# A change to a kernel

A Trainium2 kernel in raw Bass. Each change is traced through the code before it is run; then its result is given, and at the end why.

## The inputs

From the reference program:

~~~python
kernel_name = 'mk_perceiver_d2_seqx_r8_5f9300'
~~~

The reference program's inputs, by name, type and shape:

~~~text
x: float32 [2, 128, 256]
ctx_2048: float32 [2, 2048, 256]
L0_xattn_Wq: float32 [256, 256]
L0_xattn_Wk: float32 [256, 256]
L0_xattn_Wv: float32 [256, 256]
L0_attn_w_q: float32 [256, 2048]
L0_attn_b_q: float32 [2048]
L0_attn_w_k: float32 [256, 2048]
L0_attn_b_k: float32 [2048]
L0_attn_w_v: float32 [256, 2048]
L0_attn_b_v: float32 [2048]
L0_attn_w_o: float32 [2048, 256]
L0_attn_b_o: float32 [256]
L0_ffn_w1: float32 [682, 256]
L0_ffn_w3: float32 [682, 256]
L0_ffn_w2: float32 [256, 682]
L1_xattn_decay: float32 []
L1_xattn_W_in: float32 [256, 256]
L1_xattn_b_in: float32 [256]
L1_xattn_W_out: float32 [256, 256]
L1_xattn_b_out: float32 [256]
L1_xattn_gamma: float32 [256]
L1_xattn_beta: float32 [256]
L1_attn_W_mem: float32 [256, 288]
L1_attn_conv_k: float32 [4, 1, 288]
L1_attn_W_q: float32 [256, 512]
L1_attn_theta: float32 [1, 1, 32, 8, 8]
L1_attn_decay_slopes: float32 [28]
L1_attn_anchor_slopes: float32 [4]
L1_attn_score_scale: float32 [32]
L1_attn_W_re: float32 [32, 8, 48]
L1_attn_W_im: float32 [32, 8, 48]
L1_attn_norm_scale: float32 [1, 1, 32, 8]
L1_attn_W_out: float32 [768, 256]
L1_ffn_gate_w: float32 [16, 256]
L1_ffn_expert_gate_up: float32 [16, 352, 256]
L1_ffn_expert_down: float32 [16, 256, 176]
L1_ffn_shared_gate_up: float32 [1408, 256]
L1_ffn_shared_down: float32 [256, 704]
L1_ffn_shared_gate_vec: float32 [1, 256]
~~~

## The kernel

This version passes the check below. Parts that the changes do not touch are left out, as marked.

~~~python
from contextlib import ExitStack
import math
import concourse.bass as bass
from concourse import mybir
F32 = mybir.dt.float32
F16 = mybir.dt.float16
F32R = mybir.dt.float32r
U32 = mybir.dt.uint32
ALU = mybir.AluOpType
ACT = mybir.ActivationFunctionType
AX_X = mybir.AxisListType.X
P = 128
B, L, D = 2, 128, 256
KT = D // P
M = 2048
MB = M // P
NB = B * MB
XH, XD = 32, 8
GROUPS = XH // 4
SUBS = 4
ACC_BANKS = (7, 5)
CTX_SLOTS = V_SLOTS = P_SLOTS = 4
VP = 34
# ... lines 24 to 32 left out
SHARED = 4
UNITS = E + SHARED
ORDER = tuple(range(E, UNITS)) + tuple(range(E))
DT = 28
# ... lines 37 to 42 stand in the diff
        sems = {}
        def sem(name):
            if name not in sems:
                sems[name] = ctx.enter_context(nc.semaphore(name))
            return sems[name]
        def sb(name, shape, dt=F32):
            return ctx.enter_context(nc.sbuf_tensor("sb_" + name, shape, dt))
        ps = ctx.enter_context(nc.psum_tensor("ps", [P, 8, 512], F32))
        x = sb("x", [P, B, D])
        xn = sb("xn", [P, B, D])
# ... lines 53 to 57 left out
        id32 = sb("id32", [P, P])
        id16 = sb("id16", [P, P], F16)
# ... lines 60 to 63 left out
        w_xq = w_x[:, 0:KT * D].rearrange("p (k n) -> p k n", k=KT)
        w_xkv = w_x[:, KT * D:].rearrange("p (k n) -> p k n", k=KT)
# ... lines 66 to 80 left out
        decay = sb("decay", [P, 1])
# ... lines 82 to 90 left out
        geo = w_q4[:].rearrange("p k n -> p (k n)")
        accs = theta[:, 1024:2048].rearrange("p (b n) -> p b n", b=B)
        qraw = theta[:, 1024:1536].rearrange("p (b n) -> p b n", b=B)
        qpack = theta[:, 0:1024].bitcast(F16).rearrange("p (b n) -> p b n", b=B)
        qsq = theta[:, 1536:2048].rearrange("p (b n) -> p b n", b=B)
        qms = sb("qms", [P, B, XH])
        qrs = sb("qrs", [P, B, XH])
# ... lines 98 to 106 left out
        kraw = cut(o, 512).rearrange("p (s n) -> p s n", s=2); o += 512
# ... lines 108 to 110 left out
        kT = cut(o, 1024).bitcast(F16).rearrange("p (s g m) -> p s g m", s=2, g=GROUPS); o += 1024
        v_sb = cut(o, V_SLOTS * 16 * VP).rearrange("p (s h c) -> p s h c", s=V_SLOTS, h=16); o += V_SLOTS * 16 * VP
        probs = cut(o, 4096).rearrange("p (s a g n) -> p s a g n", s=4, a=2, g=4); o += 4096
        ksq = big[:, 12288:12800].rearrange("p (s n) -> p s n", s=2)
        kn = big[:, 12800:13056]
        kpack = big[:, 13056:14080].bitcast(F16).rearrange("p (s n) -> p s n", s=2)
        qT_x = w_ri[:].rearrange("p c t n -> p (c t n)")[:, 0:1024].bitcast(F16).rearrange(
            "p (b g n) -> p b g n", b=B, g=GROUPS)
        zer = cut(o, 256).bitcast(F16); o += 256
        rden = cut(o, 64).rearrange("p (b h) -> p b h", b=B); o += 64
        below = big[:, 13824:13824 + FCHUNK // 2].bitcast(F16)
        w_abs = big[:, 12288:12288 + HT_FFN * D]
        fsc = sb("fsc", [P, 12])
        w_tern = [big[:, 12288 + w * 768:12288 + (w + 1) * 768].bitcast(F16) for w in range(2)] + [
            w_ffn[:, 0, 0:768].bitcast(F16)]
        assert o <= ARENA, o
        dec = sb("dec", [P, 4])
        gprod = sb("gprod", [P, KT, P])
# ... lines 129 to 135 stand in the diff
        pw = sb("pw", [P, B, 32])
        logw = sb("logw", [P, 6, 32])
        iden = sb("iden", [P, B, 32])
        qkv_loads = [("w_attn", w_qkv[:, n, k], io[f"w_{c}"][:, k]) for n, c in enumerate("qkv") for k in range(KT)]
        loads = qkv_loads + [
            ("w_attn", w_o[:, 0:8], io["w_o"][:, 0:8]), ("w_attn", w_o[:, 8:16], io["w_o"][:, 8:16]),
            ("w_attn", b_qkv[:], io["b_qkv"]), ("w_attn", b_o[:], io["b_o"]),
            ("w_attn", mask[:], io["mask"]),
            ("w_ffn", w_ffn[:, 0], io["w_ffn"][:, 0]), ("w_ffn", w_ffn[:, 1], io["w_ffn"][:, 1]),
            ("w_ffn", w_ffn[:, 2], io["w_ffn"][:, 2]),
            ("w_sum", w_in[:], io["w_in"]), ("w_sum", w_out1[:], io["w_out1"]),
            ("w_sum", b_in[:], io["b_in"]), ("w_sum", vecs[:], io["vecs"]),
            ("w_phase", w_mem[:], io["w_mem"]), ("w_phase", w_conv[:], io["w_conv"]),
            ("w_phase", w_nrm[:], io["w_nrm"]), ("w_phase", small[:, 0:3], io["small"]),
            ("w_phase", tri[:], io["tri"]),
            ("w_moe", w_rt[:], io["w_rt"]), ("w_moe", iota[:], io["iota"]),
# ... lines 152 to 154 left out
            loaded[name] = loaded.get(name, 0) + 16
        block = ctx.enter_context(nc.Block())
        LN_OF = {"xattn": 0, "attn": 1, "ffn": 2, "summary": 3, "summary2": 4, "phase": 5, "moe": 6}
        WARM = {0: 20, 1: 24, 2: 24, 5: 75, 6: 24}
# ... lines 159 to 167 stand in the diff
                sp.dma_start(ctxT[:, s], io["ctx"][s]).then_inc(sem(f"ctx_loaded{s}"), 16)
            rest = list(loads)
            for m in range(CTX_SLOTS, NB):
                sp.wait_ge(sem("ctx_weighted"), m - CTX_SLOTS + 1)
                sp.dma_start(ctxT[:, m % CTX_SLOTS], io["ctx"][m]).then_inc(sem(f"ctx_loaded{m % CTX_SLOTS}"), 16)
                if rest:
# ... lines 174 to 180 stand in the diff
            sp.dma_start(w_out2, io["w_out2"]).then_inc(sem("late_loaded"), 16)
            sp.wait_ge(sem("acc_transposed"), B)
            sp.dma_start(theta[:], io["theta"]).then_inc(sem("late_loaded"), 16)
            sp.wait_ge(sem("qk_projected"), AH)
            sp.wait_ge(sem("v_projected"), AH // 2)
            for k in range(KT):
                if k:
                    sp.wait_ge(sem("h_projected"), HT_FFN)
                sp.dma_start(w_gu[:, k], io["w_gu"][k]).then_inc(sem("gu_loaded"), 16)
            sp.wait_ge(sem("y_gated"), 3 * B)
            sp.wait_ge(sem("last_y_gated"), B)
            sp.dma_start(w_down, io["w_down"]).then_inc(sem("down_loaded"), 16)
            sp.wait_ge(sem("x_final"), B)
            sp.dma_start(io["out"].rearrange("b l d -> l b d"), x[:]).then_inc(sem("stored"), 16)
            sp.wait_ge(sem("stored"), 16)
# ... lines 196 to 208 left out
        xf_half = cut(2560, 512).bitcast(F16).rearrange("p (c k n) -> p c k n", c=2, k=KT)
# ... lines 210 to 242 left out
        def layer_norm(dve, k, add=None, src=x, normed=True, apart=False):
            def normalise(b):
                dve.wait_ge(sem("ln_rstd"), B * k + b + 1)
                nc.vector.tensor_scalar(xn[:, b], src[:, b], mv[:, b, 0:1], rstd[:, b:b + 1], ALU.subtract,
                                        ALU.mult).then_inc(sem("ln_normed"), 1)
# ... lines 248 to 258 left out
        def ln_copy(dve, n, bank):
            dve.wait_ge(sem("ln_transposed"), n + 1)
            nc.vector.tensor_copy(xnT[:, :, :, 3:], ps[:, bank].rearrange("p (k b l) -> p k b l", k=KT, b=B)
                                  ).then_inc(sem("xnT_ready"), 1)
        def split_x(dve, half, bank, name):
            t = ps[:, bank].rearrange("p (k n) -> p k n", k=KT)
            high = half[:, 0] if half.dtype == F16 else half[:, 0].bitcast(F32)
            nc.vector.tensor_copy(half[:, 0], t).then_inc(sem(name + "_high"), 1)
            dve.wait_ge(sem(name + "_high"), 1)
            nc.vector.tensor_tensor(half[:, 1], t, high, ALU.subtract).then_inc(sem(name + "_low"), 1)
        def ln_rstd(act, k, batch=None):
            for b in range(B) if batch is None else (batch,):
# ... lines 271 to 273 left out
                nc.scalar.activation(rstd[:, b:b + 1], lnv[:, b:b + 1], ACT.Exp, scale=-0.5).then_inc(sem("ln_rstd"), 1)
        def keep_warm(n, bank):
            o = ones[:].bitcast(F16)
            for _ in range(n):
                nc.tensor.matmul(ps[:, bank, 0:256], o[:, 0:P], o, start=True, stop=True)
        def ln_transpose(pe, k, bank):
# ... lines 280 to 284 left out
            for b in range(B):
                pe.wait_ge(sem("ln_normed"), B * (k - (k > LN_OF["summary2"])) + b + 1)
                for kt in range(KT):
                    i = nc.tensor.transpose(ps[:, bank, (kt * B + b) * P:(kt * B + b + 1) * P],
# ... lines 289 to 383 left out
        def head_high(act, i):
            if i >= 2:
                act.wait_ge(sem("qk_projected"), i - 1)
            for w in range(2):
                nc.scalar.copy(qk_half[:, i % 2, 0, w], head_weights(i)[:, w]).then_inc(sem("qk_high"), 1)
        def value_weights(g):
            return w_qkv[:, 2, :, g * 256:(g + 1) * 256]
        def values_high(act, g):
            if g:
                act.wait_ge(sem("v_projected"), g)
            nc.scalar.copy(wv_half[:, 0], value_weights(g)).then_inc(sem("wv_high"), 1)
        def pool_attention(pool):
            def head_low(i):
                pool.wait_ge(sem("qk_high"), 2 * (i + 1))
                for w in range(2):
                    ins = nc.gpsimd.tensor_tensor(qk_half[:, i % 2, 1, w], head_weights(i)[:, w],
                                                  qk_half[:, i % 2, 0, w].bitcast(F32), ALU.subtract)
                ins.then_inc(sem("qk_low"), 1)
            def values_low(g):
                pool.wait_ge(sem("wv_high"), g + 1)
                nc.gpsimd.tensor_tensor(wv_half[:, 1], value_weights(g), wv_half[:, 0].bitcast(F32), ALU.subtract
# ... lines 405 to 412 left out
        def scalar_attention(act):
            act.wait_ge(sem("w_attn"), loaded["w_attn"])
            act.wait_ge(sem("kv_projected"), NB)
# ... lines 416 to 423 left out
            nc.scalar.activation(logw[:, 1], logw[:, 0], ACT.Exp, scale=-1.0).then_inc(sem("slope_step"), 1)
# ... lines 425 to 431 left out
            def take_values(g):
# ... lines 433 to 435 left out
                nc.scalar.copy(v_at[:, g % 4].rearrange("p b n -> p (b n)"), ps[:, 2]).then_inc(sem("v_copied"), 1)
            for i in range(AH + 2):
# ... lines 438 to 440 left out
                if 0 <= h < AH:
# ... lines 442 to 444 left out
                    for b in range(B):
                        nc.scalar.activation(p_at[:, h % 2, b], s_at[:, h % 2, b], ACT.Exp,
# ... lines 447 to 449 left out
                if 0 <= h < AH:
# ... lines 451 to 453 left out
                    nc.scalar.copy(pT_at[:, h % 2], ps[:, 4, 0:256].rearrange("p (b n) -> p b n", b=B)
# ... lines 455 to 459 left out
        def vector_attention(dve, add_previous):
# ... lines 461 to 466 left out
            def ternary(w, s):
# ... lines 468 to 471 left out
                V.scalar_tensor_tensor(w_tern[w][:, n], w_ffn[:, w, n], fsc[:, w + 6:w + 7], below, ALU.is_gt,
                                       ALU.subtract).then_inc(sem("ffn_ternary"), 1)
            for i in range(AH + 3):
                h = i - 2
                if 0 <= h < AH:
                    dve.wait_ge(sem("p_exp"), 2 * (h + 1))
                    step(dve, V.reciprocal(st_at[:, h % 2, 2], st_at[:, h % 2, 1]))
                    V.tensor_tensor(p_at[:, h % 2], p_at[:, h % 2],
                                    st_at[:, h % 2, 2, :, None].to_broadcast([P, B, L]), ALU.mult
                                    ).then_inc(sem("p_normed"), 1)
                if i < AH:
# ... lines 483 to 485 left out
                    V.tensor_scalar(qT[:, i % 2], ps[:, i % 2, 0:256], b_qkv[:, 0, i:i + 1], AD ** -0.5, ALU.add,
                                    ALU.mult).then_inc(sem("qk_taken"), 1)
# ... lines 488 to 490 left out
                if 0 <= h < AH:
# ... lines 492 to 494 left out
                    V.tensor_tensor(s_at[:, h % 2], ps[:, 3, 0:256].rearrange("p (b n) -> p b n", b=B),
                                    mask[:, None, :].to_broadcast([P, B, L]), ALU.add).then_inc(sem("s_masked"), 1)
                    dve.wait_ge(sem("s_masked"), h + 1)
                    V.tensor_reduce(st_at[:, h % 2, 0], s_at[:, h % 2], AX_X, ALU.max, negate=True
                                    ).then_inc(sem("s_negmax"), 1)
                h = i - 3
                if 0 <= h < AH:
                    dve.wait_ge(sem("o_summed"), h + 1)
                    V.tensor_scalar(oT_at[:, h], ps[:, 5, 0:256], b_qkv[:, 2, h:h + 1], None, ALU.add
# ... lines 504 to 510 stand in the diff
                    dve.wait_ge(sem("state_summed"), 1)
                    V.tensor_copy(state[:, 0:11], ps[:, 6, 0:11]).then_inc(sem("state_read"), 1)
                    dve.wait_ge(sem("state_read"), 1)
                    V.tensor_scalar(fsc[:, 3:6], state[:, 8:11], 1.0 / (HID * D), None, ALU.mult).then_inc(sem("ffn_scaled"), 1)
                    step(dve, V.tensor_scalar(bg[:], b_in[:], gsum[:, 0:1], None, ALU.mult))
                    dve.wait_ge(sem("ffn_scaled"), 1)
                    step(dve, V.tensor_scalar(fsc[:, 6:9], fsc[:, 3:6], 0.5, None, ALU.mult))
                    step(dve, V.tensor_scalar(fsc[:, 9:12], fsc[:, 3:6], -0.5, None, ALU.mult))
                    for et in range(KT):
                        step(dve, V.tensor_scalar(smean[:, et], state[:, et * B:et * B + B], bg[:, et:et + 1], 1.0 / M,
                                                  ALU.add, ALU.mult))
                    V.tensor_copy(smb, smean[:, :, :, None].to_broadcast([P, KT, B, P])).then_inc(sem("state_taken"), 1)
                if 6 <= i < 18:
                    ternary(*divmod(i - 6, 4))
                if i == AH // 2:
# ... lines 526 to 528 left out
                    step(dve, V.tensor_tensor(logw[:, 5], logw[:, 4], small[:, 2], ALU.mult))
                    for b in range(B):
                        step(dve, V.tensor_tensor(x[:, b], x[:, b], b_o[:], ALU.add))
                if i == AH + 1:
                    dve.wait_ge(sem("summary_ready"), 1)
                    step(dve, V.tensor_tensor(sumo, ps[:, 2].rearrange("p (b n) -> p b n", b=B),
                                              vecs[:, 0:1, :].to_broadcast([P, B, D]), ALU.add))
# ... lines 536 to 564 left out
        def scalar_ffn(act):
# ... lines 566 to 569 left out
            nc.scalar.copy(w2_tern, w_tern[2]).then_inc(sem("w2_ready"), 1)
            for j in range(HT_FFN + 1):
                if j < HT_FFN:
# ... lines 573 to 575 left out
                    nc.scalar.activation(silu_f[:, j % 2], ps[:, 1 + j % 4, 0:256], ACT.Silu, scale=fsc[:, 3:4]
                                         ).then_inc(sem("h_gated"), 1)
                t = j - 1
                if t >= 0:
# ... lines 580 to 582 left out
                    nc.scalar.copy(g_half[:, t % 4, 0], gT[:, t]).then_inc(sem("g_high"), 1)
        def vector_ffn(dve, add_previous):
# ... lines 585 to 588 left out
            for j in range(HT_FFN + 1):
                if j < HT_FFN:
                    dve.wait_ge(sem("h_gated"), j + 1)
                    V.scalar_tensor_tensor(gT[:, j], ps[:, 1 + j % 4, 256:512], fsc[:, 4:5], silu_f[:, j % 2], ALU.mult,
                                           ALU.mult).then_inc(sem("g_ready"), 1)
                t = j - 1
                if t >= 0:
                    dve.wait_ge(sem("g_high"), t + 1)
                    V.tensor_tensor(g_half[:, t % 4, 1], gT[:, t], g_half[:, t % 4, 0].bitcast(F32), ALU.subtract
                                    ).then_inc(sem("g_split"), 1)
            dve.wait_ge(sem("g_used"), HT_FFN)
            def add(b):
                step(dve, V.scalar_tensor_tensor(x[:, b], ps[:, 5 + b, 0:D], fsc[:, 5:6], x[:, b], ALU.mult, ALU.add))
            return add
        def vector_summary(dve, add_previous):
            V = nc.vector
            layer_norm(dve, LN_OF["summary"], add_previous)
            def add_summary(b):
                dve.wait_ge(sem("ln_normed"), B * LN_OF["summary"] + b + 1)
                step(dve, V.tensor_tensor(xn[:, b], xn[:, b], sumo[:, b], ALU.add))
            layer_norm(dve, LN_OF["summary2"], add_summary, xn, normed=False)
            def add(b):
                step(dve, V.scalar_tensor_tensor(xn[:, b], xn[:, b], mv[:, b, 0:1], vecs[:, 1], ALU.subtract, ALU.mult))
                dve.wait_ge(sem("ln_rstd"), B * LN_OF["summary2"] + b + 1)
                dve.wait_ge(sem("beta_added"), b + 1)
                step(dve, V.scalar_tensor_tensor(x[:, b], xn[:, b], rstd[:, b:b + 1], x[:, b], ALU.mult, ALU.add))
# ... lines 615 to 700 left out
        def vector_phase(dve, add_previous):
# ... lines 702 to 713 left out
            def fraction(kq):
                s = kq % 2
                V.tensor_tensor(frac[:, s], turns[:, s], frac[:, s], ALU.subtract).then_inc(sem("frac_ready"), 1)
# ... lines 717 to 735 left out
            V.tensor_tensor(pw[:], pw[:], logw[:, 5:6, :].to_broadcast([P, B, 32]), ALU.add).then_inc(sem("logp_ready"), 1)
# ... lines 737 to 751 left out
            for j in range(FT):
# ... lines 753 to 758 left out
                for c in range(2):
                    V.tensor_tensor(pa[:, j % 3, c], ps[:, 1 + j % 2].rearrange("p (c n) -> p c n", c=2),
                                    qf[kq][:, 2 * c:2 * c + 2], ALU.mult).then_inc(sem("state_used"), 1)
# ... lines 762 to 778 left out
            for b in range(B):
                V.tensor_tensor(yv[:, b, 576:768].rearrange("p (k n) -> p k n", n=24), ysc[:, 1, b, :, 0:24], ysg[1][:, b],
                                ALU.mult).then_inc(sem("last_y_gated"), 1)
# ... lines 782 to 787 left out
        def scalar_phase(act):
            ln_rstd(act, LN_OF["phase"])
            act.wait_ge(sem("logp_ready"), 1)
            nc.scalar.activation(pw[:], pw[:], ACT.Exp).then_inc(sem("pw_ready"), 1)
            def waves(kq):
# ... lines 793 to 799 left out
                nc.scalar.activation(cs[:, s, 1], frac[:, s], ACT.Sin, scale=TWO_PI).then_inc(sem("sin_ready"), 1)
# ... lines 801 to 810 left out
            def take_queries(kq):
                act.wait_ge(sem("q4_projected"), kq + 1)
                nc.scalar.copy(qf[kq][:, 0:2], ps[:, 3 + kq].rearrange("p (c n) -> p c n", c=2)).then_inc(sem("q4_taken"), 1)
                nc.scalar.activation(qf[kq][:, 2], ps[:, 3 + kq, 256:512], ACT.Copy, scale=-1.0).then_inc(sem("q4_taken"), 1)
                nc.scalar.copy(qf[kq][:, 3], ps[:, 3 + kq, 0:256]).then_inc(sem("q4_taken"), 1)
# ... lines 816 to 827 left out
        def pool_phase(pool):
            G = nc.gpsimd
# ... lines 830 to 836 left out
            def gate_y(kq):
                pool.wait_ge(sem("y_silu"), kq + 1)
                for b in range(B):
                    G.tensor_tensor(yv[:, b, kq * 192:kq * 192 + 192].rearrange("p (k n) -> p k n", n=24),
                                    ysc[:, kq % 2, b, :, 0:24], ysg[kq % 2][:, b], ALU.mult).then_inc(sem("y_gated"), 1)
# ... lines 842 to 929 left out
        def unit_high(act, u):
            if u >= 2:
                act.wait_ge(sem("gu_projected"), B * (u - 1))
            nc.scalar.copy(gu_half[:, u % 2, 0], unit_weights(u)).then_inc(sem("gu_high"), 1)
        def pool_experts(pool):
            for u in range(UNITS):
                pool.wait_ge(sem("gu_high"), u + 1)
                nc.gpsimd.tensor_tensor(gu_half[:, u % 2, 1], unit_weights(u),
                                        gu_half[:, u % 2, 0].bitcast(F32), ALU.subtract).then_inc(sem("gu_low"), 1)
        def scalar_experts(act):
# ... lines 940 to 944 left out
            nc.scalar.activation(ex[:, :, 16:17], lg[:, :, 16:17], ACT.Exp, scale=-1.0).then_inc(sem("shared_exp"), 1)
            act.wait_ge(sem("lg_shifted"), 1)
            nc.scalar.activation(ex[:, :, 0:16], ex[:, :, 0:16], ACT.Exp).then_inc(sem("routes_exp"), 1)
# ... lines 948 to 964 left out
        def take_H(act, n):
# ... lines 966 to 968 left out
            if PAIRS[n] + 2 < DT:
                nc.scalar.copy(HT[:, n % 4].rearrange("p t b n -> p (t b n)"), ps[:, 6 + n % 2]).then_inc(sem("HT_taken"), 1)
            else:
                w = UNITS * EI - (DT - 1) * P
                nc.scalar.copy(HT[:, n % 4, 0].rearrange("p b n -> p (b n)"), ps[:, 6 + n % 2, 0:256]
                               ).then_inc(sem("HT_last"), 1)
                nc.scalar.copy(HT[0:w, n % 4, 1].rearrange("p b n -> p (b n)"), ps[0:w, 6 + n % 2, 256:512]
                               ).then_inc(sem("HT_taken"), 1)
        def vector_experts(dve, add_previous):
            V = nc.vector
            layer_norm(dve, LN_OF["moe"], add_previous)
            ln_copy(dve, 4, 0)
# ... lines 981 to 984 left out
            step(dve, V.tensor_reduce(lmax, lg[:, :, 0:16], AX_X, ALU.max))
            V.tensor_tensor(ex[:, :, 0:16], lg[:, :, 0:16], lmax[:, :, None].to_broadcast([P, B, 16]), ALU.subtract
# ... lines 987 to 990 left out
            step(dve, V.tensor_copy(cw[:, :, E:UNITS], ex[:, :, 16:17].to_broadcast([P, B, SHARED])))
# ... lines 992 to 994 left out
            for k in range(B * UNITS):
                u, b = ORDER[k // B], k % B
                dve.wait_ge(sem("g_gated"), k + 1)
                V.scalar_tensor_tensor(H[:, b, u * EI:(u + 1) * EI], ps[:, 2 + k % 4, EI:2 * EI], cw[:, b, u:u + 1],
                                       esg[:, k % 4], ALU.mult, ALU.mult).then_inc(sem("h_ready"), 1)
# ... lines 1000 to 1004 left out
                if k == 2:
                    step(dve, V.tensor_copy(topf, topi))
                    step(dve, V.tensor_tensor(eq, iota[:, None, None, :].to_broadcast([P, B, TOPK, E]),
                                              topf[:, :, 0:TOPK, None].to_broadcast([P, B, TOPK, E]), ALU.is_equal))
                if k == 3:
                    step(dve, V.tensor_reduce(msk, eq.rearrange("p b k n -> p b n k"), AX_X, ALU.add))
                    step(dve, V.tensor_tensor(msk, msk, ex[:, :, 0:16], ALU.mult))
                if k == 4:
                    step(dve, V.tensor_reduce(cws, msk, AX_X, ALU.add))
                    step(dve, V.reciprocal(cws, cws))
                if k == 5:
                    step(dve, V.tensor_tensor(cw[:, :, 0:E], msk, cws[:, :, None].to_broadcast([P, B, E]), ALU.mult))
# ... lines 1017 to 1029 left out
        def pool_rest(pool):
            G = nc.gpsimd
# ... lines 1032 to 1034 left out
            for c in range(2):
                G.tensor_tensor(w_ri[:, c], w_ri[:, c], w_nrm[:, :, None].to_broadcast([P, FT, 96]), ALU.mult
# ... lines 1037 to 1039 left out
            for kt in range(KT):
                for w in range(CONV):
                    G.tensor_tensor(w_cm[:, kt, w], w_mem[:, kt], w_conv[:, w], ALU.mult).then_inc(sem("w_cm_ready"), 1)
            for b in range(B):
                pool.wait_ge(sem("ln_normed"), B * LN_OF["summary"] + b + 1)
                G.tensor_tensor(x[:, b], x[:, b], vecs[:, 2], ALU.add).then_inc(sem("beta_added"), 1)
# ... lines 1046 to 1048 left out
        def _(dve):
            V = nc.vector
            V.memset(ones[:], 1.0).then_inc(sem("ones_set"), 1)
            V.memset(zer, 0.0).then_inc(sem("zeros_set"), 1)
            V.memset(xnT[:, :, :, 0:3], 0.0)
            V.memset(v_sb, 0.0).then_inc(sem("v_cleared"), 1)
# ... lines 1055 to 1063 stand in the diff
                step(dve, V.reciprocal(dec[:, 2:3], dec[:, 1:2]))
            def decay_weights(t):
                first = geo[:, t * P - 1:t * P] if t else 0.0
                V.tensor_tensor_scan(geo[:, t * P:(t + 1) * P], dec[:, 2:3].to_broadcast([P, P]),
# ... lines 1068 to 1073 stand in the diff
                                ).then_inc(sem("q_meansq"), 1)
            def norm_q(b):
                dve.wait_ge(sem("q_rstd"), b + 1)
                step(dve, V.tensor_tensor(xn[:, b].rearrange("p (h d) -> p h d", d=XD),
                                          qraw[:, b].rearrange("p (h d) -> p h d", d=XD),
                                          qrs[:, b, :, None].to_broadcast([P, XH, XD]), ALU.mult))
            def pack_q(b):
                qn = xn[:, b]
                pack = qpack[:, b].rearrange("p (h s r d) -> p h s r d", s=2, r=2, d=XD)
                qn3 = qn.rearrange("p (h d) -> p h d", d=XD)
# ... lines 1084 to 1093 stand in the diff
            def take_v(t):
                if t >= V_SLOTS:
                    dve.wait_ge(sem("pv_done"), SUBS * (t - V_SLOTS + 1))
                for r in range(2):
                    i = V.tensor_copy(v_sb[:, t % V_SLOTS, :, 25 * r:25 * r + 8],
                                      ps[:, 7, 256 + 128 * r:384 + 128 * r].rearrange("p (h d) -> p h d", d=XD))
                i.then_inc(sem("kv_taken"), 1)
            def mean_squares(t):
                dve.wait_ge(sem("k_squared"), t + 1)
                V.tensor_reduce(kms[:, t % 2], ksq[:, t % 2].rearrange("p (h d) -> p h d", d=XD), AX_X, ALU.add
                                ).then_inc(sem("k_meansq"), 1)
            def pack_keys(t):
                dve.wait_ge(sem("k_rstd"), t + 1)
                knb = kn.rearrange("p (h d) -> p h d", d=XD)
                V.tensor_tensor(knb, kraw[:, t % 2].rearrange("p (h d) -> p h d", d=XD),
                                krs[:, t % 2, :, None].to_broadcast([P, XH, XD]), ALU.mult
# ... lines 1110 to 1113 left out
                pack = kpack[:, t % 2].rearrange("p (h s r d) -> p h s r d", s=2, r=2, d=XD)
                V.tensor_copy(pack[:, :, 0, 0], knb).then_inc(sem("k_high"), 1)
                dve.wait_ge(sem("k_high"), t + 1)
                V.tensor_tensor(pack[:, :, 0, 1], knb, pack[:, :, 0, 0], ALU.subtract).then_inc(sem("k_low"), 1)
# ... lines 1118 to 1120 left out
            def take_keys(t):
# ... lines 1122 to 1124 left out
                V.tensor_copy(kT[:, t % 2], ps[:, 7 if t else 5].bitcast(F16).rearrange("p (g m) -> p g m", g=GROUPS)
                              ).then_inc(sem("k_ready"), 1)
            def take_acc(b):
                dve.wait_ge(sem("pv_done"), SUBS * MB * (b + 1))
# ... lines 1129 to 1171 stand in the diff
                dve.wait_ge(sem("acc_transposed"), b + 1)
                t = ps[:, ACC_BANKS[b]].rearrange("p (j g r c) -> p j g r c", j=4, g=4, r=2)
                step(dve, V.reciprocal(rden[:, b].rearrange("p (h o) -> p h o", o=1),
                                       ps[:, ACC_BANKS[b]].rearrange("p (h c) -> p h c", c=16)[:, :, 8:9]))
                rd = rden[:, b].rearrange("p (j g r) -> p j g r", j=4, g=4)
                heads = xn[:, b].rearrange("p (r g j d) -> p r j g d", r=2, g=4, j=4)
                for r in range(2):
                    i = V.tensor_tensor(heads[:, r], t[:, :, :, r, 0:8],
                                        rd[:, :, :, r, None].to_broadcast([P, 4, 4, XD]), ALU.mult)
                i.then_inc(sem("heads_taken"), 1)
                dve.wait_ge(sem("heads_taken"), b + 1)
                step(dve, V.tensor_tensor(x[:, b], x[:, b], xn[:, b], ALU.add))
            vector_rest(dve, add_context)
        @block.gpsimd
        def _(pool):
            G = nc.gpsimd
            def square_keys(t):
                pool.wait_ge(sem("k_taken"), t + 1)
                G.tensor_tensor(ksq[:, t % 2], kraw[:, t % 2], kraw[:, t % 2], ALU.mult).then_inc(sem("k_squared"), 1)
            def split_context(t):
                pool.wait_ge(sem(f"ctx_loaded{t % CTX_SLOTS}"), 16 * (t // CTX_SLOTS + 1))
                if t >= 2:
                    pool.wait_ge(sem("kv_projected"), t - 1)
                G.tensor_copy(ctx_half[:, t % 2, 0], ctxT[:, t % CTX_SLOTS]).then_inc(sem("ctx_high"), 1)
                pool.wait_ge(sem("ctx_high"), t + 1)
                G.tensor_tensor(ctx_half[:, t % 2, 1], ctxT[:, t % CTX_SLOTS], ctx_half[:, t % 2, 0].bitcast(F32),
                                ALU.subtract).then_inc(sem("ctx_split"), 1)
            def weigh_context(t):
                pool.wait_ge(sem("geo_ready"), min(t + 1, MB))
                g = geo[:, None, (t % MB) * P:(t % MB + 1) * P].to_broadcast([P, KT, P])
                if t % MB == 0:
                    G.tensor_tensor(uacc[:, t // MB], ctxT[:, t % CTX_SLOTS], g, ALU.mult).then_inc(sem("ctx_weighted"), 1)
                    return
                pool.wait_ge(sem("ctx_weighted"), t)
# ... lines 1206 to 1251 stand in the diff
                nc.scalar.copy(qraw[:, b], ps[:, 1 + b, 0:256]).then_inc(sem("q_copied"), 1)
            def q_rstd(b):
                act.wait_ge(sem("q_meansq"), b + 1)
                nc.scalar.activation(qrs[:, b], qms[:, b], ACT.Ln, bias=1e-6, scale=1.0 / XD).then_inc(sem("q_log"), 1)
                act.wait_ge(sem("q_log"), b + 1)
# ... lines 1257 to 1271 stand in the diff
                act.wait_ge(sem("k_log"), t + 1)
                nc.scalar.activation(krs[:, t % 2], kln, ACT.Exp, scale=-0.5).then_inc(sem("k_rstd"), 1)
            def exps(n):
                act.wait_ge(sem("scores_done"), n // 2 + 1)
                if n >= P_SLOTS:
                    act.wait_ge(sem("pv_done"), n - P_SLOTS + 1)
# ... lines 1278 to 1296 stand in the diff
            T = nc.tensor
            def project(t):
# ... lines 1299 to 1304 stand in the diff
                    if t == 0 and n != 1:
                        pe.wait_ge(sem(("wkv_high", None, "wkv_split")[n]), 1)
                    for kt in range(KT):
                        i = T.matmul(ps[:, 7], ctx_half[:, t % 2, c, kt], wkv_half[:, d, kt], start=(n + kt == 0),
                                     stop=(n == 2 and kt == KT - 1))
                i.then_inc(sem("kv_projected"), 1)
            def turn_keys(t):
# ... lines 1312 to 1319 stand in the diff
                        i = T.transpose(out[r:r + 32, g * P:(g + 1) * P], kpack[:, t % 2, g * P + r:g * P + r + 32], id16[:])
                i.then_inc(sem("k_transposed"), 1)
            def turn_queries(b, bank):
                for g in range(GROUPS):
                    i = T.transpose(ps[:, bank].bitcast(F16)[:, g * P:(g + 1) * P], qpack[:, b, g * P:(g + 1) * P], id16[:])
                i.then_inc(sem("q_transposed"), 1)
            def scores(p):
                t, half = p // 2, p % 2
                pe.wait_ge(sem("k_ready"), t + 1)
                if p:
                    pe.wait_ge(sem("exp_done"), 2 * p - 1)
                for gg in range(4):
                    for j in range(4):
                        rows, n = slice(32 * j, 32 * j + 32), 2 * p + j // 2
                        i = T.matmul(ps[:, 2 * (n % 3) + j % 2, gg * P:(gg + 1) * P], kT[rows, t % 2, 4 * half + gg],
                                     qT_x[rows, t // MB, 4 * half + gg], start=True, stop=True)
                i.then_inc(sem("scores_done"), 1)
            def values(n):
                t, half = n // SUBS, n % SUBS // 2
                pe.wait_ge(sem("exp_done"), n + 1)
                head = slice(0, 9) if half == 0 else slice(9, VP)
                m = head.stop - head.start
                for a in range(2):
                    j = 2 * (n % 2) + a
                    for gg in range(4):
                        i = T.matmul(ps[32 * gg:32 * gg + m, 6, j * P:(j + 1) * P], v_sb[:, t % V_SLOTS, 4 * gg + j, head],
                                     probs[:, n % P_SLOTS, a, gg], start=False, stop=False, skip_group_check=True)
                i.then_inc(sem("pv_done"), 1)
            def turn_acc(b):
                for j in range(4):
                    if j % 2 == 0:
                        pe.wait_ge(sem("acc_taken"), 2 * b + j // 2 + 1)
                    i = T.transpose(ps[:, ACC_BANKS[b], j * P:(j + 1) * P], accs[:, b, j * P:(j + 1) * P], id32[:])
                i.then_inc(sem("acc_transposed"), 1)
            def open_acc():
# ... lines 1355 to 1361 stand in the diff
            pe.wait_ge(sem("wq_loaded"), 16)
            for b in range(B):
                for kt in range(KT):
                    i = T.matmul(ps[:, 1 + b, 0:256], xnT[:, kt, b, 3:], w_xq[:, kt], start=(kt == 0), stop=(kt == KT - 1))
# ... lines 1366 to 1375 left out
            turn_queries(0, 4)
            keep_warm(4, 0)
            turn_keys(0)
            pe.wait_ge(sem("q_ready"), 1)
            pe.wait_ge(sem("q_copied"), 2)
            for t in range(NB):
                scores(2 * t)
                if t == 0:
                    project(2)
                    scores(1)
                    values(0)
                    turn_keys(1)
                    project(3)
# ... lines 1389 to 1398 stand in the diff
                    turn_acc(0)
                scores(2 * t + 1)
                values(SUBS * t - 1)
                if t == MB:
                    project(t + 3)
# ... lines 1404 to 1411 stand in the diff
            turn_acc(1)
            tensor_rest(pe)
def layout(inputs):
    import numpy as np
# ... lines 1416 to 1424 left out
    c = f["ctx_2048"][:, ::-1].reshape(B, MB, P, KT, P)
    A["ctx"] = c.transpose(0, 1, 4, 3, 2).reshape(NB, P, KT, P)
    A["w_xq"] = tiles(f["L0_xattn_Wq"].T)
    kv = np.concatenate([f["L0_xattn_Wk"], f["L0_xattn_Wv"]])
    A["w_xkv"] = tiles(np.concatenate([kv[0::2], kv[1::2]]).T)
# ... lines 1430 to 1437 left out
    A["decay"] = rows(f["L1_xattn_decay"].reshape(1))
# ... lines 1439 to 1465 left out
    A["id32"] = np.eye(P, dtype=np.float32)
# ... lines 1467 to 1471 left out
def kernel(**inputs):
# ... lines 1473 to 1475 left out
    io, arrays = {}, {}
    for name, a in layout(inputs).items():
        arrays[f"in_{name}"] = a
        io[name] = nc.dram_tensor(f"in_{name}", a.shape, mybir.dt.from_np(a.dtype), kind="ExternalInput").ap()
    io["out"] = nc.dram_tensor("out", (B, L, D), F32, kind="ExternalOutput").ap()
    build_program(nc, io)
    return run_bass_kernel_spmd(nc, [arrays], core_ids=[0]).results[0]["out"]
~~~

## The check

Each version is built for the chip and then run in the instruction-level simulator with its race detector on. The run must end, and the outputs must be finite and agree with the reference within bounds. A version can fail by a data race, a semaphore race, a deadlock, NaN or inf, wrong values, a read of memory that it has not written, or a refusal by the build. The simulator fills memory that was never written with NaN and refuses most reads of bytes that still belong to an earlier tile.

## Change 1, to the kernel above

~~~diff
--- before.py
+++ after.py
@@ -37,6 +37,8 @@
 TWO_PI = 2.0 * math.pi
 ARENA = 9792
 ROUND_MAGIC = 1.5 * 2.0 ** 23
+ACT_VALUES = (1, 2, 3, 4)
+TURN_AT = 13
 def build_program(nc, io):
     ctx = ExitStack()
     with ctx:
@@ -129,7 +131,7 @@
         uacc = sb("uacc", [P, B, KT, P])
         usum = sb("usum", [P, KT, B])
         gsum = sb("gsum", [P, 1])
-        gsums = sb("gsums", [P, 4])
+        gsums = sb("gsums", [P, MB])
         state = sb("state", [P, 16])
         smean = sb("smean", [P, KT, B])
         bg = sb("bg", [P, KT])
@@ -159,9 +161,10 @@
         @block.sync
         def _(sp):
             sp.dma_start(x[:], io["x"].rearrange("b l d -> l b d")).then_inc(sem("x_loaded"), 16)
-            sp.dma_start(id32[:], io["id32"]).then_inc(sem("x_loaded"), 16)
+            sp.dma_start(id32[:], io["id32"]).then_inc(sem("id32_loaded"), 16)
+            sp.dma_start(w_xkv, io["w_xkv"]).then_inc(sem("wkv_loaded"), 16)
+            sp.dma_start(w_xq, io["w_xq"]).then_inc(sem("wq_loaded"), 16)
             sp.dma_start(ctxT[:, 0], io["ctx"][0]).then_inc(sem("ctx_loaded0"), 16)
-            sp.dma_start(decay[:], io["decay"]).then_inc(sem("decay_loaded"), 16)
             sp.dma_start(ctxT[:, 1], io["ctx"][1]).then_inc(sem("ctx_loaded1"), 16)
             sp.dma_start(id16[:], io["id16"]).then_inc(sem("id16_loaded"), 16)
             for s in range(2, CTX_SLOTS):
@@ -174,7 +177,7 @@
                     name, dst, src = rest.pop(0)
                     sp.dma_start(dst, src).then_inc(sem(name), 16)
             sp.wait_ge(sem("ctx_weighted"), NB)
-            sp.wait_ge(sem("geo_summed"), 4)
+            sp.wait_ge(sem("geo_summed"), MB)
             sp.dma_start(w_q4[:], io["w_q4"]).then_inc(sem("late_loaded"), 16)
             sp.wait_ge(sem("scores_done"), 2 * NB)
             sp.dma_start(w_ri[:], io["w_ri"]).then_inc(sem("w_ri_loaded"), 16)
@@ -504,7 +507,7 @@
                                     ).then_inc(sem("o_taken"), 1)
                 if i == 1:
                     dve.wait_ge(sem("ctx_weighted"), NB)
-                    dve.wait_ge(sem("geo_summed"), 4)
+                    dve.wait_ge(sem("geo_summed"), MB)
                     V.tensor_reduce(gsum[:], gsums[:], AX_X, ALU.add).then_inc(sem("u_ready"), 1)
                     V.tensor_reduce(usum[:].rearrange("p k b -> p b k"), uacc[:], AX_X, ALU.add).then_inc(sem("u_ready"), 1)
                 if i == 3:
@@ -1055,9 +1058,8 @@
             dve.wait_ge(sem("v_cleared"), 1)
             V.memset(v_sb[:, :, :, 8:9], 1.0)
             V.memset(v_sb[:, :, :, 33:34], 1.0)
-            dve.wait_ge(sem("x_loaded"), 32)
+            dve.wait_ge(sem("x_loaded"), 16)
             layer_norm(dve, LN_OF["xattn"])
-            ln_copy(dve, 0, 0)
             def decay_rate():
                 dve.wait_ge(sem("decay_exp"), 1)
                 step(dve, V.tensor_scalar(dec[:, 1:2], dec[:, 0:1], 1.0, None, ALU.add))
@@ -1068,6 +1070,8 @@
                                      ones[:, 0:1].to_broadcast([P, P]), first, ALU.mult, ALU.add
                                      ).then_inc(sem("geo_ready"), 1)
                 dve.wait_ge(sem("geo_ready"), t + 1)
+            def sum_weights(n):
+                V.tensor_reduce(gsums[:, n:n + 1], geo[:, n * P:(n + 1) * P], AX_X, ALU.add).then_inc(sem("geo_summed"), 1)
             def mean_squares_q(b):
                 dve.wait_ge(sem("q_squared"), b + 1)
                 V.tensor_reduce(qms[:, b], qsq[:, b].rearrange("p (h d) -> p h d", d=XD), AX_X, ALU.add
@@ -1084,10 +1088,6 @@
                 step(dve, V.tensor_copy(pack[:, :, 0, 0], qn3))
                 step(dve, V.tensor_tensor(pack[:, :, 1, 0], qn3, pack[:, :, 0, 0], ALU.subtract))
                 V.tensor_copy(pack[:, :, :, 1], pack[:, :, :, 0]).then_inc(sem("q_packed"), 1)
-            def take_q(b):
-                dve.wait_ge(sem("q_transposed"), b + 1)
-                V.tensor_copy(qT_x[:, b], ps[:, 7].bitcast(F16).rearrange("p (g n) -> p g n", g=GROUPS)
-                              ).then_inc(sem("q_ready"), 1)
             def take_k(t):
                 dve.wait_ge(sem("kv_projected"), t + 1)
                 V.tensor_copy(kraw[:, t % 2], ps[:, 7, 0:256]).then_inc(sem("k_taken"), 1)
@@ -1129,43 +1129,38 @@
                 for c in range(2):
                     V.tensor_copy(accs[:, b, c * 256:(c + 1) * 256], ps[:, 6, c * 256:(c + 1) * 256]
                                   ).then_inc(sem("acc_taken"), 1)
+            decay_rate()
+            ln_copy(dve, 0, 0)
             dve.wait_ge(sem("wkv_high"), 1)
             V.tensor_tensor(wkv_half[:, 1], w_xkv, wkv_half[:, 0].bitcast(F32), ALU.subtract).then_inc(sem("wkv_split"), 1)
-            decay_rate()
+            decay_weights(0)
+            decay_weights(1)
             mean_squares_q(0)
-            decay_weights(0)
-            take_k(0)
             norm_q(0)
+            dve.wait_ge(sem("kv_projected"), 1)
+            take_v(0)
             mean_squares(0)
             pack_q(0)
             pack_keys(0)
-            take_k(1)
+            mean_squares(1)
             take_keys(0)
-            take_v(1)
-            mean_squares(1)
-            decay_weights(1)
             pack_keys(1)
             for t in range(NB):
                 if t + 2 < NB:
                     take_k(t + 2)
-                    take_v(t + 2)
+                    if t + 2 not in ACT_VALUES:
+                        take_v(t + 2)
                     if t + 2 < MB:
                         decay_weights(t + 2)
+                    else:
+                        sum_weights(t + 2 - MB)
                     mean_squares(t + 2)
-                if t == 6:
-                    take_q(1)
                 if t + 1 < NB:
                     take_keys(t + 1)
-                if t == MB:
-                    take_acc(0)
                 if t + 2 < NB:
                     pack_keys(t + 2)
-                if t == 1:
+                if t == 4:
                     mean_squares_q(1)
-                if MB <= t < MB + 4:
-                    n = t - MB
-                    V.tensor_reduce(gsums[:, n:n + 1], geo[:, n * 512:(n + 1) * 512], AX_X, ALU.add
-                                    ).then_inc(sem("geo_summed"), 1)
             def add_context(b):
                 if b == 1:
                     take_acc(1)
@@ -1206,46 +1201,46 @@
                 G.tensor_tensor(gprod[:], ctxT[:, t % CTX_SLOTS], g, ALU.mult).then_inc(sem("ctx_weighed"), 1)
                 pool.wait_ge(sem("ctx_weighed"), t - t // MB)
                 G.tensor_tensor(uacc[:, t // MB], uacc[:, t // MB], gprod[:], ALU.add).then_inc(sem("ctx_weighted"), 1)
-            def pack_q1():
-                b = 1
+            qn1 = xn[:, 1].rearrange("p (h d) -> p h d", d=XD)
+            pack1 = qpack[:, 1].rearrange("p (h s r d) -> p h s r d", s=2, r=2, d=XD)
+            def norm_q1():
                 pool.wait_ge(sem("q_rstd"), 2)
-                qn = xn[:, b]
-                G.tensor_tensor(qn.rearrange("p (h d) -> p h d", d=XD), qraw[:, b].rearrange("p (h d) -> p h d", d=XD),
-                                qrs[:, b, :, None].to_broadcast([P, XH, XD]), ALU.mult).then_inc(sem("q1_normed"), 1)
+                pool.wait_ge(sem("q_copied"), 2)
+                G.tensor_tensor(qn1, qraw[:, 1].rearrange("p (h d) -> p h d", d=XD),
+                                qrs[:, 1, :, None].to_broadcast([P, XH, XD]), ALU.mult).then_inc(sem("q1_normed"), 1)
+            def high_q1(r):
                 pool.wait_ge(sem("q1_normed"), 1)
-                pack = qpack[:, b].rearrange("p (h s r d) -> p h s r d", s=2, r=2, d=XD)
-                qn1 = qn.rearrange("p (h d) -> p h d", d=XD)
-                for r in range(2):
-                    G.tensor_copy(pack[:, :, 0, r], qn1).then_inc(sem("q1_high"), 1)
-                pool.wait_ge(sem("q1_high"), 2)
-                for r in range(2):
-                    i = G.tensor_tensor(pack[:, :, 1, r], qn1, pack[:, :, 0, r], ALU.subtract)
-                i.then_inc(sem("q1_packed"), 1)
+                G.tensor_copy(pack1[:, :, 0, r], qn1).then_inc(sem("q1_high"), 1)
+            def low_q1(r):
+                pool.wait_ge(sem("q1_high"), r + 1)
+                G.tensor_tensor(pack1[:, :, 1, r], qn1, pack1[:, :, 0, r], ALU.subtract).then_inc(sem("q1_packed"), 1)
             split_context(0)
             split_context(1)
+            weigh_context(0)
             split_context(2)
-            square_keys(1)
+            weigh_context(1)
             split_context(3)
-            weigh_context(0)
-            weigh_context(1)
             for t in range(2, NB):
                 square_keys(t)
                 if t + 2 < NB:
                     split_context(t + 2)
                 weigh_context(t)
-                if t == 4:
-                    pack_q1()
+                if t == TURN_AT - 6:
+                    norm_q1()
+                if TURN_AT - 5 <= t < TURN_AT - 3:
+                    high_q1(t - TURN_AT + 5)
+                if TURN_AT - 3 <= t < TURN_AT - 1:
+                    low_q1(t - TURN_AT + 3)
             pool_rest(pool)
         @block.scalar
         def _(act):
             nc.scalar.preload_act_table_set("natural_log_exp_and_others")
-            act.dma_start(w_xkv, io["w_xkv"]).then_inc(sem("wkv_loaded"), 16)
-            act.dma_start(w_xq, io["w_xq"]).then_inc(sem("wq_loaded"), 16)
+            act.dma_start(decay[:], io["decay"]).then_inc(sem("decay_loaded"), 16)
             ln_rstd(act, LN_OF["xattn"])
+            act.wait_ge(sem("decay_loaded"), 16)
+            nc.scalar.activation(dec[:, 0:1], decay[:], ACT.Exp, scale=-1.0).then_inc(sem("decay_exp"), 1)
             act.wait_ge(sem("wkv_loaded"), 16)
             nc.scalar.copy(wkv_half[:, 0], w_xkv).then_inc(sem("wkv_high"), 1)
-            act.wait_ge(sem("decay_loaded"), 16)
-            nc.scalar.activation(dec[:, 0:1], decay[:], ACT.Exp, scale=-1.0).then_inc(sem("decay_exp"), 1)
             def take_queries(b):
                 act.wait_ge(sem("q_projected"), b + 1)
                 nc.scalar.activation(qsq[:, b], ps[:, 1 + b, 0:256], ACT.Square).then_inc(sem("q_squared"), 1)
@@ -1257,15 +1252,21 @@
                 if b == 0:
                     act.wait_ge(sem("q_copied"), 1)
                 nc.scalar.activation(qrs[:, b], qrs[:, b], ACT.Exp, scale=-0.5).then_inc(sem("q_rstd"), 1)
+            def first_keys(t):
+                act.wait_ge(sem("kv_projected"), t + 1)
+                nc.scalar.activation(ksq[:, t], ps[:, 7, 0:256], ACT.Square).then_inc(sem("k_squared"), 1)
+                nc.scalar.copy(kraw[:, t], ps[:, 7, 0:256]).then_inc(sem("k_taken"), 1)
+            def first_values(t):
+                if t >= V_SLOTS:
+                    act.wait_ge(sem("pv_done"), SUBS * (t - V_SLOTS + 1))
+                act.wait_ge(sem("kv_projected"), t + 1)
+                for r in range(2):
+                    i = nc.scalar.copy(v_sb[:, t % V_SLOTS, :, 25 * r:25 * r + 8],
+                                       ps[:, 7, 256 + 128 * r:384 + 128 * r].rearrange("p (h d) -> p h d", d=XD))
+                i.then_inc(sem("kv_taken"), 1)
             take_queries(0)
             q_rstd(0)
-            act.wait_ge(sem("k_taken"), 1)
-            nc.scalar.activation(ksq[:, 0], kraw[:, 0], ACT.Square).then_inc(sem("k_squared"), 1)
-            act.wait_ge(sem("v_cleared"), 1)
-            for r in range(2):
-                i = nc.scalar.copy(v_sb[:, 0, :, 25 * r:25 * r + 8],
-                                   ps[:, 7, 256 + 128 * r:384 + 128 * r].rearrange("p (h d) -> p h d", d=XD))
-            i.then_inc(sem("kv_taken"), 1)
+            first_keys(0)
             def key_rstd(t):
                 act.wait_ge(sem("k_meansq"), t + 1)
                 nc.scalar.activation(kln, kms[:, t % 2], ACT.Ln, bias=1e-6, scale=1.0 / XD).then_inc(sem("k_log"), 1)
@@ -1278,19 +1279,31 @@
                 bank = 2 * (n % 3)
                 nc.scalar.activation(probs[:, n % P_SLOTS].rearrange("p a g n -> p a (g n)"), ps[:, bank:bank + 2],
                                      ACT.Exp, scale=XD ** -0.5).then_inc(sem("exp_done"), 1)
+            def turned_queries(b, bank):
+                act.wait_ge(sem("q_transposed"), b + 1)
+                nc.scalar.copy(qT_x[:, b], ps[:, bank].bitcast(F16).rearrange("p (g n) -> p g n", g=GROUPS)
+                               ).then_inc(sem("q_ready"), 1)
             key_rstd(0)
             take_queries(1)
-            act.wait_ge(sem("q_transposed"), 1)
-            nc.scalar.copy(qT_x[:, 0], ps[:, 4].bitcast(F16).rearrange("p (g n) -> p g n", g=GROUPS)
-                           ).then_inc(sem("q_ready"), 1)
+            first_keys(1)
+            act.wait_ge(sem("v_cleared"), 1)
+            first_values(1)
             key_rstd(1)
+            turned_queries(0, 4)
             for t in range(NB):
                 for c in range(SUBS):
                     exps(SUBS * t + c)
+                    if c == 0 and t + 2 in ACT_VALUES:
+                        first_values(t + 2)
                     if c == 1 and t + 2 < NB:
                         key_rstd(t + 2)
-                    if t == 2 and c == 0:
+                    if t == 6 and c == 0:
                         q_rstd(1)
+                    if t == TURN_AT and c == 2:
+                        turned_queries(1, 2 * ((SUBS * t + 1) % 3))
+                    if t == MB and c == 0:
+                        act.wait_ge(sem("pv_done"), SUBS * MB)
+                        nc.scalar.copy(accs[:, 0], ps[:, 6]).then_inc(sem("acc_taken"), 2)
             scalar_rest(act)
         @block.tensor
         def _(pe):
@@ -1299,6 +1312,7 @@
                 pe.wait_ge(sem("ctx_split"), t + 1)
                 if t >= 1:
                     pe.wait_ge(sem("kv_taken"), t)
+                    pe.wait_ge(sem("k_taken"), t)
                 if t >= 3:
                     pe.wait_ge(sem("k_ready"), t - 1)
                 for n, (c, d) in enumerate(HALF_PRODUCTS):
@@ -1312,8 +1326,7 @@
                 pe.wait_ge(sem("k_packed"), t + 1)
                 if t >= 1:
                     pe.wait_ge(sem("kv_taken"), min(t + 2, NB))
-                if t == 7:
-                    pe.wait_ge(sem("q_ready"), 2)
+                    pe.wait_ge(sem("k_taken"), min(t + 2, NB))
                 out = ps[:, 7 if t else 5].bitcast(F16)
                 for g in range(GROUPS):
                     for r in range(0, P, 32):
@@ -1355,7 +1368,7 @@
                 T.matmul(ps[:, 6], zer[:, 0:128], zer, start=True, stop=False, skip_group_check=True)
             pe.wait_ge(sem("ones_set"), 1)
             keep_warm(WARM[LN_OF["xattn"]], 0)
-            pe.wait_ge(sem("x_loaded"), 32)
+            pe.wait_ge(sem("id32_loaded"), 16)
             ln_transpose(pe, LN_OF["xattn"], 0)
             keep_warm(6, 6)
             pe.wait_ge(sem("xnT_ready"), 1)
@@ -1389,10 +1402,6 @@
                     continue
                 values(SUBS * t - 3)
                 values(SUBS * t - 2)
-                if t == 6:
-                    pe.wait_ge(sem("q1_packed"), 1)
-                    pe.wait_ge(sem("kv_taken"), t + 3)
-                    turn_queries(1, 7)
                 if t + 1 < NB:
                     turn_keys(t + 1)
                 else:
@@ -1404,8 +1413,14 @@
                     pe.wait_ge(sem("acc_taken"), 2)
                     open_acc()
                 values(SUBS * t)
+                if t == TURN_AT:
+                    pe.wait_ge(sem("q1_packed"), 2)
+                    pe.wait_ge(sem("exp_done"), SUBS * t + 2)
+                    turn_queries(1, 2 * ((SUBS * t + 1) % 3))
                 if t != MB and t + 3 < NB:
                     project(t + 3)
+                if t == TURN_AT:
+                    pe.wait_ge(sem("q_ready"), 2)
             values(SUBS * NB - 3)
             values(SUBS * NB - 2)
             values(SUBS * NB - 1)
~~~

### Trace

1. The hunks, in order:
 - Constants ACT_VALUES and TURN_AT are added.
 - `gsums` grows from [P,4] to [P,MB].
 - SP loads id32 under its own semaphore and takes over w_xkv and w_xq; decay leaves SP.
 - `geo_summed` waits become MB, in SP and in vector_attention.
 - DVE waits `x_loaded` 16; `ln_copy` and `decay_rate` move; sum_weights is added; take_q and the first take_k calls go; take_acc(0) leaves DVE.
 - Pool's pack_q1 is cut into five pieces; weigh_context(0) and (1) move earlier.
 - ACT loads decay, gains first_keys, first_values and turned_queries, and copies accumulator bank 6 at t == MB.
 - PE adds `k_taken` waits in project and turn_keys, waits `id32_loaded`, and moves turn_queries(1) from bank 7 at t=6 to a score bank at t=13.

2. Constants: M=2048 gives MB=16 and NB=32. decay_weights(t+2) covers blocks 2..15 at t=0..13, after blocks 0 and 1. sum_weights(t+2-16) runs at t=14..29 with n=0..15: sixteen increments, columns 0..15 of gsums, blocks of 128 over 2048 columns of geo. Both waits ask for 16, and gsums is fully written before `V.tensor_reduce(gsum[:], gsums[:]...)`. SP overwrites w_q4 only after 16 sums and ctx_weighted NB. This agrees.

3. Loads. x is waited with 16 on DVE, and one DMA carries that semaphore. id32 is waited by PE before ln_transpose. w_xkv and w_xq keep their names and targets of 16. decay is waited by ACT before the Exp. A left-out line that waits `x_loaded` 32 would matter; none is printed.

4. Start order. ACT runs ln_rstd, then the decay Exp, then wkv_high. DVE runs layer_norm, decay_rate, ln_copy, the wkv split, then decay_weights(0) and (1). Could Pool's early weigh_context(0) block project(0)? From Pool, project(0) needs only split_context(0), and the geo blocks precede every kv_projected wait on DVE. split_context(2) waits kv_projected 1 and split_context(3) waits 2; these need splits 0 and 1. No cycle.

5. Does kv_taken, incremented by two engines, race? DVE gives 1 (take_v(0)), ACT gives 2..5, DVE the rest. Project(t) does `wait_ge(sem("kv_taken"), t)`, and each taker waits for kv_projected t+1, directly or through take_k. So increment t+1 follows increment t through PE. k_taken is chained alike: ACT 1 and 2, then DVE. Pool's first k_squared increment, the third, follows k_taken 3 and so project(2), which waited k_taken 2 from ACT, issued after both Squares. Chained.

6. First trips. PE at t=0: scores(0), project(2), scores(1), values(0), turn_keys(1), project(3). turn_keys(1) needs kv_taken 3, from first_values(2) after exps(0), and k_taken 3 from take_k(2). At t=1 turn_keys(2) needs kv_taken 4, from ACT after exps(4), which needs scores(2), already issued. first_values(4) waits pv_done 4, and values(3) precedes project(4). DVE resumes with take_v(5). No wait is circular.

7. Does pack_keys(0) read kraw before ACT's copy is done? It waits only k_rstd 1. ACT issues `nc.scalar.copy(kraw[:, t], ...)` before key_rstd, whose final Exp posts k_rstd. The Trainium skill's PSUM page calls the ScalarE queue strict FIFO, and first_values likewise uses only its second copy's increment for two copies. The later increment therefore covers the copy, if the detector holds that rule. The wait on q_copied 1 in q_rstd(0) is a hint that it might not. This stays a small doubt.

8. WAR on ksq and kraw: square_keys(2) writes ksq[0] after k_taken 3, which DVE posts after mean_squares(0). take_k(2) and take_k(3) follow pack_keys(0) and (1) on DVE. Ordered.

9. Bank 7 has a new pairing. At t=0 ACT reads `ps[:, 7, 0:256]` while DVE's take_v(0) reads columns 256:512; both wait only kv_projected 1. At blocks 2..4 take_k (DVE) and first_values (ACT) do the same. The bytes are disjoint and all are reads; PE's writes wait on both semaphores. The Trainium skill's PSUM page says two engines in one bank and quadrant collide even when both read. On silicon this is a real hazard. Whether the detector counts a read against a read is not shown; as a byte race there is none. This is the riskiest access.

10. Query 1. DVE posts q_meansq 2 at the end of t=4, ACT q_rstd(1) comes at t=6, and Pool norm_q1 at t=7 after square_keys(7) and split_context(9). PE reaches scores(12) for ACT's t=6 without more from Pool. high_q1 runs at 8 and 9, low_q1 at 10 and 11, with q1_normed and q1_high waited between Pool instructions. q1_packed reaches 2.

11. PE at t=13 waits exp_done 54, so exps(53) has finished with bank 2*(53%3)=4. scores(27) uses banks 0..3 (n=54, 55). turn_queries(1) writes bank 4; ACT at c=2 reads bank 4 after q_transposed 2. PE then runs project(16) and waits q_ready 2 before scores(28), whose n=56 uses banks 4 and 5. From PE, ACT needs scores(27) to get there. Closed.

12. Accumulator at t=16: ACT finishes exps(64), then waits pv_done 64. PE needs exp_done 65 for scores(33), already posted, then values(63) makes 64. turn_keys(17) before it needs k_packed 18 from DVE t=15, plus k_taken 19 from take_k(18) and kv_taken 19 from take_v(18), which waits pv_done 60. All are reachable before ACT resumes. `acc_taken` rises by 2, PE waits 2 before open_acc, and DVE later makes 3 and 4. accs[:,0] overlies both qraw batches; the last reader, norm_q1, is ordered through q1_packed, PE and q_transposed. The step of 2 on a compute semaphore is unusual; the skill's overview gives compute increments as 1, so a little risk of refusal remains.

13. Weighing: no deadlock, semaphore race or wrong index was found. The exposed points are the simultaneous bank 7 reads of step 9 and, less, steps 7 and 12. The bank 7 bytes are protected from PE by the paired kv_taken and k_taken waits in project and turn_keys. The forecast is a pass, with a bank conflict as the main alternative.

Verdict before the run: it passes the check (chance of passing: 66 in 100).

### Result

The version failed with a data race.

~~~text
PsumBankConflict: PSUM bank conflict (core 0): DVE READ(ps) and the earlier Activation READ(ps) both use PSUM bank 7, partitions 0-31, and nothing orders them: the earlier instruction is Activation instruction #13 and engine DVE is only synchronized with Activation instructions through #11.
Prior Instruction I-2172 : ACT TensorCopy out=[dt.float32@sb_arena_set+1024:[[9792, 128], [1, 256]]] in=[dt.float32@ps_set+3584:[[4096, 128], [1, 256]]]  update:S[k_taken]++1
Current Instruction I-200 : DVE TensorCopy wait:S[kv_projected]>=1 out=[dt.float32@sb_arena_set+2720:[[9792, 128], [34, 16], [1, 8]]] in=[dt.float32@ps_set+3840:[[4096, 128], [1, 128]]] 
~~~

## Trying a fix

Step 9 found it: Activation #13 is the copy in `first_keys(0)`, and the DVE read is `take_v(0)`, which waits only `kv_projected` 1. Its pair in blocks 2 to 4, `take_k` against `first_values`, needs the same. Waits on `k_taken` order both.

~~~diff
--- before.py
+++ after.py
@@ -1139,4 +1139,5 @@
             norm_q(0)
             dve.wait_ge(sem("kv_projected"), 1)
+            dve.wait_ge(sem("k_taken"), 1)
             take_v(0)
             mean_squares(0)
@@ -1261,4 +1262,5 @@
                     act.wait_ge(sem("pv_done"), SUBS * (t - V_SLOTS + 1))
                 act.wait_ge(sem("kv_projected"), t + 1)
+                act.wait_ge(sem("k_taken"), t + 1)
                 for r in range(2):
                     i = nc.scalar.copy(v_sb[:, t % V_SLOTS, :, 25 * r:25 * r + 8],
~~~

Each `k_taken` increment follows the last key read of its block, so value reads start after it. `take_k(2)` to `take_k(4)` need only keys, projections and ACT work issued before the matching `first_values`, so no cycle arises. For block 1 the wait asks for ACT's own increment. The remaining risk is a later fault that this one hid, such as the bank handover at t == 13 or the accumulator copy. Chance of passing: 77 in 100.

The patched version passed the check.

The run confirms both new `k_taken` waits together; neither was tested alone, and the patched version was not run on a chip. The patch cures the fault, giving up the overlap of the two engines' bank 7 reads in blocks 0 and 2 to 4. The forecast's "need only keys, projections and ACT work" leaves out Pool: `take_k(3)` follows `mean_squares(2)`, which waits for Pool's `k_squared`. No cycle follows from it.

## Why change 1 failed

The deciding rule comes from the message and agrees with the Trainium skill's PSUM page: two engines must not share a bank and quadrant at once, reads against reads and disjoint columns included. Before the change, ScalarE waited `k_taken` from VectorE's `take_k(0)` before its value copy, and VectorE alone read blocks 2 to 4. On a chip overlapping reads would do harm: the page measures error 1004 and wrong data.

The trace in hindsight. Step 9 found the right place and even cited the skill's rule that reads collide. It then left open whether the detector counts a read against a read, and step 13 turned protection "from PE" into a pass.

The replaced line `act.wait_ge(sem("k_taken"), 1)` ahead of the ACT value copy showed an order that the change dropped. Protection from TensorE says nothing about the order of the two readers.

Step 9 also grouped blocks 2..4 with block 0. That second instance is real by the same rule, though no run reached it, and the new wait in `first_values` closes it in the patched version.

The small doubt of step 12 (`acc_taken` by 2) stands in lines that the patch does not touch, and the patched version passed. The pass does not settle step 7's doubt about `kraw`: the new `k_taken` waits, on VectorE before `take_v(0)` and on ScalarE in `first_values(1)` before `key_rstd(1)`, now order `pack_keys(0)` and `pack_keys(1)` behind the two copies.

To carry over. When a change splits the readout of one PSUM bank between ScalarE and VectorE and both read the same quadrant, look for waits that order one reader after the other, directly or through a third engine; a shared wait on the TensorE producer and disjoint columns do not order them.
